# A change to a kernel

A Trainium2 kernel in raw Bass. Each change is traced through the code before it is run; then its result is given, and at the end why.

## The inputs

From the reference program:

~~~python
kernel_name = 'mk_flamingo_gated_d2_seqx_r8_696e46'
~~~

The reference program's inputs, by name, type and shape:

~~~text
x: float32 [4, 256, 256]
ctx_1024: float32 [4, 256, 128]
g_xattn: float32 [2]
g_ffn: float32 [2]
L0_xattn_Wq: float32 [128, 128]
L0_xattn_bq: float32 [128]
L0_xattn_Wk: float32 [128, 128]
L0_xattn_bk: float32 [128]
L0_ffn_w_gate_up: float32 [2048, 256]
L0_ffn_w_proj: float32 [256, 1024]
L1_xattn_in_proj_w: float32 [256, 128]
L1_xattn_conv_w: float32 [256, 4]
L1_xattn_conv_b: float32 [256]
L1_xattn_x_proj_w: float32 [40, 256]
L1_xattn_dt_proj_w: float32 [256, 8]
L1_xattn_dt_proj_b: float32 [256]
L1_xattn_A_log: float32 [256, 16]
L1_xattn_D: float32 [256]
L1_ffn_router_weight: float32 [256, 64]
L1_ffn_gate_proj: float32 [64, 256, 96]
L1_ffn_up_proj: float32 [64, 256, 96]
L1_ffn_down_proj: float32 [64, 96, 256]
~~~

## The kernel

This version passes the check below. Parts that the changes do not touch are left out, as marked.

~~~python
from contextlib import ExitStack
import numpy as np
import concourse.bass as bass
from concourse import mybir
ALU = mybir.AluOpType
ACT = mybir.ActivationFunctionType
AX = mybir.AxisListType
F32 = mybir.dt.float32
BF16 = mybir.dt.bfloat16
F16 = mybir.dt.float16
F32R = mybir.dt.float32r
I16 = mybir.dt.int16
I32 = mybir.dt.int32
P = 128
B, L, D, C = 4, 256, 256, 128
TOK = B * L
NT = TOK // P
# ... lines 18 to 20 left out
DI, DS, DR, DC = 256, 16, 8, 4
XD = DR + 2 * DS
# ... lines 23 to 34 left out
LN_EPS = 1e-5
# ... lines 36 to 44 left out
STEPS = PHASES * DS
# ... lines 46 to 50 left out
def load_of_C(q):
    return q % (DS // 2) + (DS // 2) * (q // DS)
def silus_before(f):
    return sum(1 if g in ON_DVE else 2 for g in range(f))
class Semaphores:
    def __init__(self, sem):
# ... lines 57 to 68 left out
        self.delta_sb = sem("delta_sb")
# ... lines 70 to 74 left out
        self.sum_ok = sem("sum_ok")
        self.y_sb = sem("y_sb")
        self.moe_ready = sem("moe_ready")
        self.r_w = sem("r_w")
        self.xn_sb = sem("xn_sb")
        self.ld_routed = sem("ld_routed")
        self.m_y_ps = sem("m_y_ps")
        self.cb_out = sem("cb_out")
        self.st_out = sem("st_out")
        self.c_fix = sem("c_fix")
        self.c_ident = sem("c_ident")
        self.ln_stats = sem("ln_stats")
        self.ln_v = sem("ln_v")
        self.ln_r = sem("ln_r")
        self.q_cast = sem("q_cast")
        self.q_scales = sem("q_scales")
# ... lines 91 to 96 stand in the diff
        self.du_sb = sem("du_sb")
        self.xm_ps = sem("xm_ps")
        self.acc_ok = sem("acc_ok")
        self.xs_rest = sem("xs_rest")
        self.xs_lo = sem("xs_lo")
        self.scan_ok = sem("scan_ok")
        self.y_turned = sem("y_turned")
        self.last_ok = sem("last_ok")
        self.hsq_ok = sem("hsq_ok")
        self.ss_sb = sem("ss_sb")
        self.rms_ok = sem("rms_ok")
        self.r_mask = sem("r_mask")
        self.r_topsum = sem("r_topsum")
        self.m_idx = sem("m_idx")
        self.m_ye = sem("m_ye")
        self.idx_ok = sem("idx_ok")
# ... lines 113 to 124 left out
        self.en_max = sem("en_max")
# ... lines 126 to 129 left out
        self.sp_exp = sem("sp_exp")
# ... lines 131 to 153 left out
        self.en_ps = sem("en_ps")
        self.att_n = sem("att_n")
        self.x1_sb = sem("x1_sb")
# ... lines 157 to 181 left out
def build(nc, x, ctx_in, g_xattn, g_ffn, Wq, bq, Wk, bk, w_gate_up, w_proj, in_proj_w, conv_w, conv_b,
          x_proj_w, dt_proj_w, dt_proj_b, A_log, D_skip, router_w, gate_proj, up_proj, down_proj, out):
    with ExitStack() as stack:
        def sb(name, shape, dt=F32):
            return stack.enter_context(nc.sbuf_tensor(name, shape, dt))
        def sem(name):
            return stack.enter_context(nc.semaphore(name))
        bank = [stack.enter_context(nc.psum_tensor(f"bank{i}", [P, 512], F32)) for i in range(8)]
        bc_rows = nc.dram_tensor("bc_rows", [2 * DS, TOK], F32, kind="Internal").ap()
        routed = nc.dram_tensor("routed", [TOK, XW], F32, kind="Internal").ap()
        sums = nc.dram_tensor("sums", [NACC * AROWS, D], F32, kind="Internal").ap()
        x_res = sb("x_res", [P, NT, D])
# ... lines 194 to 204 left out
        tg = sb("tg", [P, 4])
        A_sb = sb("A_sb", [P, 2, DS])
        u = sb("u", [P, 2, TOK])
        xin = sb("xin", [P, 2, B, L + DC - 1])
        skip_diag = part(xin[:, 0, 0, 0:1], (P, 2), (1, P), offset=TOK)
        delta = sb("delta", [P, 2, TOK])
        du = sb("du", [P, 2, TOK])
        bc_buf = sb("bc_buf", [P, 4, TOK])
        Bbc, Cbc = bc_buf[:, 0:2], bc_buf[:, 2:4]
        ctx_sb = part(Bbc[:, 0, 0:1], (C, NT), (1, C))
        w_small = part(Bbc[:, 1, 0:1], (C, 2), (1, C))
        wq_sb = part(Bbc[:, 1, 0:1], (C, 2), (1, C), offset=2 * C)
        xp_sb = Bbc[0:XD, 1, 4 * C:4 * C + DI]
        vec_rows = Bbc[0:8, 1, 7 * C:8 * C]
        dtw_sb = part(Bbc[:, 1, 0:1], (DR, 2), (1, DR), offset=6 * C)
# ... lines 220 to 233 left out
        att = wguT[:, :, :].rearrange("p a b -> p (a b)").bitcast(F32).rearrange("p (j m) -> p j m", m=L)
        xdbl = part(wpT[0:XR, 0, 0:1], (1, TOK))
        attT = ffn[:, 0:4].rearrange("p a (b m) -> p (a b) m", m=L)
# ... lines 237 to 242 left out
        C_all = part(arena[:, 0:1], (512, DS), (1, 512))
# ... lines 244 to 250 left out
        q_cols = (slice(0, 16 * D), slice(16 * D, NQ))
# ... lines 252 to 255 left out
        q_groups = (slice(0, 16 * D // GROUP), slice(16 * D // GROUP, NG))
# ... lines 257 to 259 left out
        mv = sb("mv", [P, NT, 2])
        ssum = sb("ssum", [P, NT])
        rstd = sb("rstd", [P, NT])
        nmax = sb("nmax", [P, NT])
# ... lines 264 to 291 left out
        d0, u0, s0 = delta[:, 0, 0:1], du[:, 0, 0:1], xs[:, 0, 0, :].bitcast(F32)
# ... lines 293 to 334 left out
        acc_rows = [v.rearrange(tiles, d=D) for v in (delta[:, :, :], du[:, :, :], u[:, :, :], Bbc)]
# ... lines 336 to 347 left out
        halves = range(2)
        xn = [xw[:, j, 0:D] for j in range(NT)]
        def of_step(k):
            phase, n = k // DS, k % DS
            th, h = phase // 2, phase % 2
            return th, h, n, slice(th * 512, th * 512 + 512)
        @block.sync
        def _(sp):
            sp.dma_start(ctx_sb[:, :, :], ctx_in.rearrange("b (h p) c -> p (b h) c", p=P)).then_inc(s.ld_ctx, 16)
            sp.dma_start(w_small[:, :, :], in_proj_w.rearrange("(h p) d -> p h d", p=P)).then_inc(s.ld_inproj, 16)
            sp.dma_start(x_res[:, :, :], x.rearrange("b (h p) d -> p (b h) d", p=P)).then_inc(s.ld_x, 16)
# ... lines 359 to 369 left out
            sp.dma_start(bc_rows[0:DS], xdbl[DR:DR + DS, :]).then_inc(s.st_bc, 16)
            sp.dma_start(bc_rows[DS:2 * DS], xdbl[B_ROW:B_ROW + DS, :]).then_inc(s.st_bc, 16)
            sp.wait_ge(s.st_bc, 32)
            sp.wait_ge(s.en_ps, NT)
# ... lines 374 to 377 left out
            def b_load(q):
# ... lines 379 to 382 left out
                sp.dma_start(B_buf[q % 3], rows(q, DS)).then_inc(ld_B[q % 2], 16)
            def c_load(q):
# ... lines 385 to 387 left out
                if q >= DS:
                    sp.wait_ge(s.prod_ok, q - DS // 2 + 1)
# ... lines 390 to 402 left out
            for q in range(PAIRS):
# ... lines 404 to 407 left out
                if (q + 2) % DS < DS // 2 and q + 2 < PAIRS:
# ... lines 409 to 413 left out
            for c in range(2):
                t = slice(4 * c, 4 * c + 4)
# ... lines 416 to 438 left out
            for a in range(NACC):
                for k in others[a::NACC]:
                    sp.wait_ge(m_scatter[k], 16 * ROUNDS)
                for q in range(4):
                    sum_load(a, slice(2 * q, 2 * q + 2), ld_comb[4 * a + q])
# ... lines 444 to 446 left out
            sp.wait_ge(s.st_out, 16 * B)
# ... lines 448 to 450 left out
        def _(pool):
# ... lines 452 to 463 left out
            pool.affine_select(out=tri[:, :], in_=ones_b[:, :], compare_op=ALU.is_gt, fill=0.0, base=0,
                               pattern=[[1, P]], channel_multiplier=-1).then_inc(s.c_ident, 1)
            pool.memset(zeros_b[:, :], 0.0).then_inc(s.c_ident, 1)
            pool.iota(spare_row[:, :], [[0, 1]], base=TOK + 1, channel_multiplier=1,
                      allow_small_or_imprecise_dtypes=True).then_inc(s.c_ident, 1)
            others = [k for k in range(NX) if k not in ON_PE]
            for k in range(NX):
                plane = others.index(k) % NACC if k in others else 0
                pool.iota(part(sum_base[:, 0:1], (NX, ROUNDS), offset=k), [[0, ROUNDS]],
                          base=AROWS * plane, channel_multiplier=0, allow_small_or_imprecise_dtypes=True).then_inc(s.c_ident, 1)
            pool.iota(val[:, :, :], [[1, HI], [0, FIRST]], base=0, channel_multiplier=0,
                      allow_small_or_imprecise_dtypes=True).then_inc(s.c_ident, 1)
            pool.iota(row_of[:, :, :], [[1, NT], [0, E]], base=1, channel_multiplier=NT,
                      allow_small_or_imprecise_dtypes=True).then_inc(s.c_ident, 1)
            pool.memset(zero_f[:, :], 0.0).then_inc(s.c_pad, 1)
# ... lines 479 to 486 stand in the diff
            ln_rstd(2)
# ... lines 488 to 495 stand in the diff
                kc, c = k % 2, slice((k // 2) * 512, (k // 2) * 512 + 512)
                pool.wait_ge(s.xs_mid, k + 1)
                pool.tensor_tensor(xs[:, 2, kc, c], xnT[:, kc, c], xs[:, 1, kc, c], ALU.subtract).then_inc(s.xs_lo, 1)
            rest_low(0)
            rest_low(1)
            def product(q):
                pool.wait_ge(ld_C[q % 2], 16 * (load_of_C(q) // 2 + 1))
                pool.wait_ge(s.scan_ok, 2 * q + 2)
                a, b = 2 * (q % 2), 2 * (q % 2) + 2
                f = q // 2
                if f > 0:
                    pool.wait_ge(s.sum_ok, 4 * f - 2 + 2 * (q % 2))
                pool.tensor_tensor(prod[:, a:b, :], hs[:, a:b, :], C_all[:, 2 * (q % 8):2 * (q % 8) + 2, :], ALU.mult).then_inc(s.prod_ok, 1)
            def pool_hidden(f):
                pool.wait_ge(s.silu_ok, silus_before(f + 1))
# ... lines 511 to 513 left out
                pool.tensor_tensor(hT[f % 2], gate_sb, up_sb, ALU.mult).then_inc(s.h_ok, 1)
            def add_square(f):
                pool.wait_ge(s.hsq_ok, f + 1)
                pool.wait_ge(s.acc_ok, f + 2)
                pool.tensor_tensor(acc_sq[:, f // 8, :], acc_sq[:, f // 8, :], hsq[f % 2], ALU.add).then_inc(s.acc_ok, 1)
            def rms(c):
                pool.wait_ge(s.ss_sb, c + 1)
                pool.tensor_tensor(rinv[:, 4 * c:4 * c + 4], ssum[:, 4 * c:4 * c + 4], mhalf[:, 0:4], ALU.pow).then_inc(s.rms_ok, 1)
            for f in range(UNITS - 1):
                product(2 * f)
                if f > 0:
                    add_square(f - 1)
                if f > 0 and f not in ON_DVE:
                    pool_hidden(f)
                if f == 10:
                    rms(0)
                if f in (1, 2):
                    rest_low(f + 1)
# ... lines 532 to 540 stand in the diff
            product(PAIRS - 2)
            rms(1)
            ln_rstd(3)
            def weights(c):
                t = slice(4 * c, 4 * c + 4)
                pool.wait_ge(s.r_mask, c + 1)
                pool.wait_ge(s.r_exp, 4 * c + 4)
                pool.tensor_tensor(xw[:, t, D:XW], prob[:, t, :], mask_b[:, t, :], ALU.mult).then_inc(s.r_w, 1)
            def share(c):
                t = slice(4 * c, 4 * c + 4)
                pool.wait_ge(s.r_w, 2 * c + 1)
                pool.wait_ge(s.r_topsum, 2 * c + 2)
                pool.tensor_tensor(xw[:, t, D:XW], xw[:, t, D:XW], part(rasum[:, 4 * c:4 * c + 1], (1, 4), (0, E)), ALU.mult).then_inc(s.r_w, 1)
            ln_rstd(4, (0,))
            weights(0)
            ln_rstd(4, (1,))
# ... lines 557 to 568 left out
            def scatter(e):
# ... lines 570 to 574 left out
                pool.indirect_dma_start(out=sums, out_offset=bass.IndirectOffsetOnAxis(ap=idx2[:, k, 1:2], axis=0),
                                        in_=ye[:, k, :], in_offset=None, compute_op=ALU.add).then_inc(m_scatter[k], 16)
# ... lines 577 to 582 left out
                if e + NX < E:
                    gather(e + NX)
            for k in range(NX):
                if k not in ON_PE:
                    pool.wait_ge(m_scatter[k], 16 * ROUNDS)
                pool.wait_ge(m_gather[k], 16 * ROUNDS)
        @block.scalar
        def _(act):
            act.dma_start(xp_sb, x_proj_w).then_inc(s.ld_ssmw, 16)
            act.dma_start(dtw_sb, dt_proj_w.rearrange("(h p) r -> p h r", p=P)).then_inc(s.ld_ssmw, 16)
            act.dma_start(conv_sb[:, :, :], conv_w.rearrange("(h p) k -> p h k", p=P)).then_inc(s.ld_cols, 16)
            act.dma_start(A_sb[:, :, :], A_log.rearrange("(h p) n -> p h n", p=P)).then_inc(s.ld_cols, 16)
            for k, v in enumerate((conv_b, dt_proj_b, D_skip)):
                act.dma_start(vec_rows[2 * k:2 * k + 2, :], v.rearrange("(h p) -> h p", p=P)).then_inc(s.ld_ssmw, 16)
            for k, v in enumerate((bq, bk)):
                act.dma_start(vec_rows[6 + k:7 + k, :], v.rearrange("(a p) -> a p", a=1)).then_inc(s.ld_ssmw, 16)
# ... lines 599 to 604 stand in the diff
                act.activation(xin[:, k // 2, 2 * (k % 2):2 * (k % 2) + 2, DC - 1:], bank[(5, 6, 7, 0)[k]][:, :].rearrange("p (b l) -> p b l", l=L),
                               ACT.Copy).then_inc(s.xin_sb, 1)
            act.wait_ge(s.wT_ps, 2)
            act.wait_ge(s.c_pad, 2)
            for dst, n, src in ((0, DR, 0), (DR, DS, DR + DS)):
                act.activation(xprojT[:, :, dst:dst + n], part(bank[2][:, 0:1], (XD, 2), (1, n), offset=DI + src), ACT.Copy)
            act.activation(xprojT[:, :, B_ROW:B_ROW + DS], part(bank[2][:, 0:1], (XD, 2), (1, DS), offset=DI + DR), ACT.Copy).then_inc(s.wT_sb, 1)
            act.wait_ge(s.wT_ps, 3)
            act.activation(dtT[:, :], bank[3][0:DR, 0:DI], ACT.Copy).then_inc(s.wT_sb, 1)
            act.activation(cols[:, :], bank[3][:, DI:DI + 8], ACT.Copy).then_inc(s.wT_sb, 1)
            act.wait_ge(s.wT_ps, 4)
            act.activation(wqkT[:, :, :], part(bank[4][:, 0:1], (C, 2), (1, C)), ACT.Copy).then_inc(s.wT_sb, 1)
            act.wait_ge(s.ld_cols, NCOLS)
            act.activation(tg[:, :], gates[:, :], ACT.Tanh).then_inc(s.tg_sb, 1)
            act.activation(A_sb[:, :, :], A_sb[:, :, :], ACT.Exp).then_inc(s.Aneg, 1)
            act.wait_ge(s.Aneg, 1)
            act.activation(A_sb[:, :, :], A_sb[:, :, :], ACT.Copy, scale=-1.0).then_inc(s.Aneg, 1)
            act.wait_ge(s.ld_quant, 16)
            act.activation(q_abs[:, q_cols[0]], q_raw[:, q_cols[0]], ACT.Abs).then_inc(s.q_cast, 1)
            for k in range(4):
                act.wait_ge(s.qk_ps, k + 1)
                act.activation((qT, kT)[k // 2][:, (k % 2) * 512:(k % 2) * 512 + 512], bank[1 + k][:, :], ACT.Identity,
                               bias=cols[:, 6 + k // 2:7 + k // 2]).then_inc(s.qk_sb, 1)
            act.wait_ge(s.ld_quant2, 16)
            act.activation(q_abs[:, q_cols[1]], q_raw[:, q_cols[1]], ACT.Abs).then_inc(s.q_cast, 1)
            for k in range(4):
# ... lines 631 to 637 stand in the diff
                act.wait_ge(s.conv, 4 * h + 4)
                act.activation(u[:, h, :], u[:, h, :], ACT.Silu).then_inc(s.u_sb, 1)
            for c in range(2):
                for j in range(4 * c, 4 * c + 4):
                    act.wait_ge(s.att_r, 1)
                    act.activation(att[:, j, :], att[:, j, :], ACT.Copy, scale=rasum[:, j:j + 1]).then_inc(s.att_n, 1)
                act.wait_ge(s.xd_ps, c + 1)
                act.activation(xdbl[:, c * 512:(c + 1) * 512], bank[5 + c][0:XR, :], ACT.Copy).then_inc(s.xd_sb, 1)
            def signs(part2):
                act.activation(q_sign[:, q_cols[part2]], q_raw[:, q_cols[part2]], ACT.Sign).then_inc(s.q_cast, 1)
            signs(0)
            for b in range(B):
                act.wait_ge(s.attT_ps, b + 1)
                act.activation(attT[:, 2 * b:2 * b + 2, :], bank[1 + b][:, :].rearrange("p (a m) -> p a m", m=L), ACT.Copy).then_inc(s.attT_sb, 1)
            def normalised_rows(c):
                act.wait_ge(s.nmr_ok, c + 1)
                for j in range(4 * c, 4 * c + 4):
                    act.activation(xn[j], x_res[:, j, :], ACT.Identity, bias=nmr[:, j:j + 1], scale=rstd[:, j:j + 1]).then_inc(s.xn_sb, 1)
            for k in range(4):
                h, c = k // 2, k % 2
                act.wait_ge(s.dt_ps, k + 1)
# ... lines 659 to 667 stand in the diff
                act.wait_ge(s.sp_exp, h + 1)
                act.activation(Cbc[:, h, :], delta[:, h, :], ACT.Ln, bias=1.0).then_inc(s.sp_ln, 1)
            for h in halves:
                act.activation(skip_diag[:, h, :], ident[:, :], ACT.Copy, scale=cols[:, 4 + h:5 + h]).then_inc(s.skip_ok, 1)
            normalised_rows(1)
            def keep_quantised(k):
                act.wait_ge(s.quantT_ps, k + 1)
                src = bank[(5, 6, 7, 0)[k]][:, :].bitcast(BF16).rearrange("p (k a m) -> p k a m", k=2, m=P)
                dst = part(wguT[:, 0, 0:1], (2 * H, 2), (P, 4), (1, P), offset=k * 4 * P)
                act.activation(dst, src, ACT.Copy).then_inc(s.quantT_sb, 1)
            def keep_high(k):
                kc, c = k % 2, slice((k // 2) * 512, (k // 2) * 512 + 512)
                act.wait_ge(s.xn2T_ps, k + 1)
                act.wait_ge(s.q_step, 8)
                act.activation(xs[:, 0, kc, c], bank[1 + k][:, :], ACT.Copy).then_inc(s.xs_hi, 1)
            def keep_middle(k):
                kc, c = k % 2, slice((k // 2) * 512, (k // 2) * 512 + 512)
                act.wait_ge(s.xs_rest, k + 1)
                act.activation(xs[:, 1, kc, c], xnT[:, kc, c], ACT.Copy).then_inc(s.xs_mid, 1)
            def keep_du(p):
                act.wait_ge(s.dBu_ok, DS * p)
                if p == 1:
                    act.wait_ge(s.du_sb, 2)
                act.activation(bank[5][:, :], du[:, p % 2, (p // 2) * 512:(p // 2) * 512 + 512], ACT.Copy).then_inc(s.du_ps, 1)
            def keep_project_weights(k):
                act.wait_ge(s.quantT_ps, 5 + k)
                act.wait_ge(s.st_bc, 32)
                act.activation(wpT[:, :, k * P:k * P + P], bank[1 + k][:, :].bitcast(BF16).rearrange("p (a m) -> p a m", m=P), ACT.Copy).then_inc(s.wpT_sb, 1)
            for k in range(4):
                keep_high(k)
# ... lines 698 to 707 stand in the diff
                               part(delta[:, h, 0:1], (L, 2), (1, L - 1), offset=th * 512 + 1),
                               ACT.Exp, scale=A_sb[:, h, n:n + 1]).then_inc(s.dA_ok, 1)
            def keep_y(p):
                act.wait_ge(s.sum_ok, DS * (p + 1))
                act.activation(y_buf[:, p % 2, (p // 2) * 512:(p // 2) * 512 + 512], bank[3][:, :], ACT.Copy).then_inc(s.y_sb, 1)
            def keep_projection():
                for k in range(2):
                    act.wait_ge(s.proj_ok, 8)
                    act.activation(xw[:, 2 * k:2 * k + 2, 0:D], bank[1 + k][:, :].rearrange("p (a m) -> p a m", m=D), ACT.Copy).then_inc(s.po_copy, 1)
            def square(f):
                act.wait_ge(s.h_ok, f + 1)
                if f > 1:
                    act.wait_ge(s.acc_ok, f + 1)
                act.activation(hsq[f % 2], hT[f % 2], ACT.Square).then_inc(s.hsq_ok, 1)
            decay(0)
            decay(1)
# ... lines 724 to 758 left out
            def gate_z(c):
                act.wait_ge(s.nmr_ok, c + 3)
                for j in (4 * c, 4 * c + 2, 4 * c + 1, 4 * c + 3):
                    act.activation(xnT[:, j % 2, (j // 2) * L:(j // 2) * L + L], x_res[:, j, :], ACT.Silu,
                                   bias=nmr[:, j:j + 1], scale=rstd[:, j:j + 1]).then_inc(s.z_sb, 1)
# ... lines 764 to 768 left out
            for c in range(2):
                act.wait_ge(s.r_sub, c + 1)
                for j in range(4 * c, 4 * c + 4):
                    act.activation(prob[:, j, :], bank[1 + c][:, (j % 4) * E:(j % 4) * E + E], ACT.Exp, bias=nmax[:, j:j + 1],
                                   scale=rstd[:, j:j + 1]).then_inc(s.r_exp, 1)
                act.wait_ge(s.nmr_ok, 5 + c)
                for j in range(4 * c, 4 * c + 4):
                    act.wait_ge(s.x3_ps, j + 1)
                    act.activation(xn[j], x3_of(j), ACT.Identity, bias=nmr[:, j:j + 1], scale=rstd[:, j:j + 1]).then_inc(s.xn_sb, 1)
            for q, k in enumerate((5, 4, 0, 3)):
                act.activation(x_res[:, 2 * q:2 * q + 2, :], bank[k][:, :].rearrange("p (j d) -> p j d", d=D), ACT.Copy).then_inc(s.x3_sb, 1)
# ... lines 780 to 817 left out
        def _(pe):
# ... lines 819 to 825 left out
            for h in halves:
# ... lines 827 to 833 left out
            for h in halves:
                ins = pe.transpose(bank[2][:, DI + h * XD:DI + h * XD + XD], xp_sb[:, h * P:h * P + P], ident[0:XD, 0:XD])
            ins.then_inc(s.wT_ps, 1)
            for h in halves:
# ... lines 838 to 841 left out
            for h in halves:
                ins = pe.transpose(bank[4][:, h * P:h * P + P], wq_sb[:, h, :], ident[:, :])
            ins.then_inc(s.wT_ps, 1)
            def transpose_tokens(n, banks, done, halves=(0, 1)):
                for c in halves:
# ... lines 847 to 857 left out
            for j in range(NT):
                b = j // 2
                pe.matmul(bank[1 + b][:, (j % 2) * L:(j % 2) * L + L], qT[:, j * P:j * P + P], kT[:, b * L:b * L + L],
                          start=True, stop=True).then_inc(s.en_ps, 1)
            for c in range(2):
                pe.wait_ge(s.xn1T_sb, c + 1)
                for h in halves:
# ... lines 865 to 867 left out
            for b in range(B):
                for kh in halves:
                    for qh in halves:
                        pe.wait_ge(s.att_n, 2 * b + qh + 1)
                        ins = pe.transpose(bank[1 + b][:, kh * L + qh * P:kh * L + qh * P + P], att[:, 2 * b + qh, kh * P:kh * P + P], ident[:, :])
# ... lines 873 to 876 left out
                pe.matmul(bank[(7, 0, 5, 6)[k]][:, :], dtT[:, (k // 2) * P:(k // 2) * P + P], xdbl[0:DR, (k % 2) * 512:(k % 2) * 512 + 512],
                          start=True, stop=True).then_inc(s.dt_ps, 1)
            for j in range(NT):
                b = j // 2
                pe.wait_ge(s.attT_sb, b + 1)
                for kh in halves:
                    ins = pe.matmul(bank[1 + b][:, (j % 2) * L:(j % 2) * L + L], xnT[:, kh, j * P:j * P + P], attT[:, 2 * b + kh, :],
                                    start=kh == 0, stop=kh == 1)
                ins.then_inc(s.xm_ps, 1)
            pe.wait_ge(s.sp_relu, 4)
            pe.wait_ge(s.c_ident, 2)
            pe.wait_ge(s.q_step, 8)
            qv = q_r[:, q_cols[0]].rearrange("p (c d) -> p c d", d=D)
            for k in range(4):
                dst = bank[(5, 6, 7, 0)[k]][:, :].bitcast(BF16).rearrange("p (a m) -> p a m", m=P)
                for kc in range(2):
# ... lines 893 to 899 stand in the diff
            for k in range(2):
                pe.wait_ge(s.xs_rest, k + 1)
                dst = bank[1 + k][:, :].bitcast(BF16).rearrange("p (a m) -> p a m", m=P)
                for c in range(HC):
                    ins = pe.transpose(dst[:, c, :], pv[:, k, c * P:c * P + P], ident_b[:, :])
                ins.then_inc(s.quantT_ps, 1)
            def sum_state(a, first=False):
                for t in range(4):
                    ins = pe.matmul(bank[3][:, t * P:t * P + P], prod[:, a, t * P:t * P + P], ident[:, :], start=first and t == 0, stop=False,
                                    is_transpose=True, skip_group_check=True)
                ins.then_inc(s.sum_ok, 1)
            def sum_early(f):
                if f % 4 == 0 and f > 0:
                    pe.wait_ge(s.y_sb, f // 4)
                pe.wait_ge(s.prod_ok, 2 * f + 1)
# ... lines 915 to 989 left out
            def turn_x2(c):
# ... lines 991 to 993 left out
                for kc in range(2):
                    for j in range(4 * c, 4 * c + 4):
                        pe.wait_ge(s.x2_sb, j + 1)
                        ins = pe.transpose(bank[6 + kc][:, (j % 4) * P:(j % 4) * P + P], x_res[:, j, kc * P:kc * P + P], ident[:, :])
# ... lines 998 to 1013 left out
            def logits_of_y(c):
                pe.wait_ge(s.y2_sb, 2 * c + 2)
                for j in range(4 * c, 4 * c + 4):
                    for h in halves:
# ... lines 1018 to 1020 left out
            def add_y(c):
                for j in range(4 * c, 4 * c + 4):
                    for h in halves:
# ... lines 1024 to 1031 left out
            def turn_y(c):
                pe.wait_ge(s.y_sb, 4)
                pe.wait_ge(s.xn4T_sb, 4 * c)
                for h in halves:
# ... lines 1036 to 1134 left out
            with pe.Fori(1, ROUNDS - 1) as i:
                pe_experts(i)
            pe_experts(ROUNDS - 1, last=True)
            down(NX - 2, RING - 2, E - 2)
            turn_hidden(NX - 1, E - 1)
            down(NX - 1, RING - 1, E - 1)
            for k in range(2):
                place_of_step(k, ROUNDS)
            pe.wait_ge(s.m_oh, 1 + 3 * E // 2 - 3)
            place(0, range(8))
            pe.wait_ge(s.m_oh, 1 + 3 * E // 2)
            for q in range(4):
                place(1, (2 * q, 2 * q + 1))
        @block.vector
        def _(dve):
            def normalise(n, c):
# ... lines 1151 to 1168 stand in the diff
                dve.scalar_tensor_tensor(out=nmr[:, t], in0=mv[:, t, 0], scalar=-1.0, in1=rstd[:, t], op0=ALU.mult, op1=ALU.mult).then_inc(s.nmr_ok, 1)
            for b in range(2):
                dve.wait_ge(s.ctxT_ps, b + 1)
                dve.tensor_copy(ctxT[:, b * 512:(b + 1) * 512], bank[b][:, :]).then_inc(s.ctxT_sb, 1)
            dve.wait_ge(s.wT_ps, 1)
            dve.tensor_copy(inprojT[:, :], bank[5][:, 0:DI]).then_inc(s.ctxT_sb, 1)
            dve.wait_ge(s.ld_x, 16)
            statistics(1)
            normalise(1, 0)
            normalise(1, 1)
            dve.wait_ge(s.ld_cols, 16 * 4)
            dve.wait_ge(s.wT_sb, 3)
            def convolve(h):
                dve.wait_ge(s.xin_sb, 2 * h + 2)
                ub = u[:, h, :].rearrange("p (b l) -> p b l", l=L)
                for k in range(DC):
                    src = xin[:, h, :, k:k + L]
                    if k == 0:
                        dve.tensor_scalar(ub, src, conv_sb[:, h, 0:1], cols[:, h:h + 1], ALU.mult, ALU.add).then_inc(s.conv, 1)
                    else:
                        dve.wait_ge(s.conv, 4 * h + k)
                        dve.scalar_tensor_tensor(out=ub, in0=src, scalar=conv_sb[:, h, k:k + 1], in1=ub, op0=ALU.mult, op1=ALU.add).then_inc(s.conv, 1)
            def scales(part2):
                g = q_groups[part2]
                dve.wait_ge(s.q_cast, part2 + 1)
                dve.tensor_reduce(q_sum[:, g], qg[:, g, :], AX.X, ALU.add).then_inc(s.q_scales, 1)
                dve.wait_ge(s.q_scales, 2 * part2 + 1)
                dve.tensor_scalar(q_scale[:, g, :], part(q_sum[:, g.start:g.start + 1], (1, g.stop - g.start), (0, 2)), 1.0 / GROUP, 1e-8, ALU.mult, ALU.max).then_inc(s.q_scales, 1)
            def rest_and_mask(part2):
                t, g = q_cols[part2], q_groups[part2]
                dve.wait_ge(s.q_scales, 2 * part2 + 2)
                dve.tensor_tensor(v_pairs[:, g], over_group(part2), q_pairs[:, g], ALU.subtract).then_inc(s.q_step, 1)
                dve.wait_ge(s.q_step, 2 * part2 + 1)
                dve.tensor_tensor(q_m[:, t], q_v[:, t], q_abs[:, t], ALU.is_lt).then_inc(s.q_step, 1)
            def restored(part2):
                t = q_cols[part2]
                dve.wait_ge(s.q_step, 2 * part2 + 2)
                dve.tensor_tensor(q_v[:, t], q_v[:, t], q_abs[:, t], ALU.add).then_inc(s.q_step, 1)
            def quantised(part2):
                t = q_cols[part2]
                dve.wait_ge(s.q_cast, part2 + 3)
                dve.wait_ge(s.q_step, 6)
                dve.tensor_tensor(q_sign[:, t], q_sign[:, t], q_m[:, t], ALU.mult).then_inc(s.q_step, 1)
                dve.wait_ge(s.q_step, 2 * part2 + 7)
# ... lines 1213 to 1221 stand in the diff
            dve.reciprocal(rasum[:, :], asum[:, :]).then_inc(s.att_r, 1)
            rest_and_mask(0)
            rest_and_mask(1)
# ... lines 1225 to 1253 stand in the diff
                kc, c = k % 2, slice((k // 2) * 512, (k // 2) * 512 + 512)
                dve.wait_ge(s.xs_hi, k + 1)
                dve.tensor_tensor(xnT[:, kc, c], bank[1 + k][:, :], xs[:, 0, kc, c], ALU.subtract).then_inc(s.xs_rest, 1)
            dve.wait_ge(s.quantT_sb, 1)
            dve.wait_ge(s.u_sb, 1)
            dve.wait_ge(s.delta_sb, 1)
            dve.tensor_tensor(bank[5][:, :], delta[:, 0, 0:512], u[:, 0, 0:512], ALU.mult).then_inc(s.du_ps, 1)
            dve.wait_ge(s.quantT_sb, 2)
            def mean_squares(c, src):
                dve.wait_ge(s.ss_ps, c + 1)
                dve.tensor_scalar(ssum[:, 4 * c:4 * c + 4], src[:, 0:4], 1.0 / H, RMS_EPS, ALU.mult, ALU.add).then_inc(s.ss_sb, 1)
            def state(k):
                th, h, n, t = of_step(k)
                x, q = bank[(6, 4)[k % 2]], k // 2
                if k % DS == 0:
                    dve.wait_ge(s.du_ps, k // DS + 1)
# ... lines 1270 to 1272 left out
                dve.tensor_tensor(x[:, :], bank[5][:, :], B_buf[q % 3][:, k % 2, :], ALU.mult).then_inc(s.dBu_ok, 1)
# ... lines 1274 to 1277 left out
                dve.tensor_tensor_scan(hs[:, k % 4, :], dA[:, k % 3, :], x[:, :], 0.0, ALU.mult, ALU.add).then_inc(s.scan_ok, 1)
            def hidden(f):
# ... lines 1280 to 1283 left out
                dve.tensor_tensor(hT[f % 2], gate_sb, bank[0][:, :], ALU.mult).then_inc(s.h_ok, 1)
            for f in range(UNITS):
# ... lines 1286 to 1293 left out
                if f == 9:
                    mean_squares(0, bank[1])
                    dve.wait_ge(s.lg_ps, 1)
                    dve.tensor_tensor(router_sb[:, :, :], router_sb[:, :, :], part(bank[2][:, 0:1], (0, 2), (1, E)), ALU.subtract).then_inc(s.coef_ok, 1)
            def coefficient(c, n):
                dve.wait_ge(s.rms_ok, c + 1)
                if c == 0:
                    dve.wait_ge(s.po_copy, 2)
                else:
                    dve.wait_ge(s.proj_ok, UNITS)
                dve.tensor_scalar(coef[:, 4 * c:4 * c + 4], rinv[:, 4 * c:4 * c + 4], tg[:, 2:3], None, ALU.mult).then_inc(s.coef_ok, 1)
                dve.wait_ge(s.coef_ok, n)
            def x2(c):
                for j in range(4 * c, 4 * c + 4):
                    dve.scalar_tensor_tensor(out=x_res[:, j, :], in0=xn[j] if c == 0 else bank[1 + j // 2 - 2][:, (j % 2) * D:(j % 2) * D + D], scalar=coef[:, j:j + 1], in1=x_res[:, j, :], op0=ALU.mult, op1=ALU.add).then_inc(s.x2_sb, 1)
            def half_statistics(n, c, source, ready):
                for j in range(4 * c, 4 * c + 4):
                    dve.wait_ge(ready, j + 1 if source is x2_of else (j | 1) + 1)
                    dve.bn_stats(stats[:, j, :], source(j)).then_inc(s.ln_stats, 1)
# ... lines 1313 to 1318 stand in the diff
            dve.wait_ge(s.scan_ok, STEPS)
            dve.wait_ge(s.sum_ok, 4 * (UNITS - 1))
            dve.tensor_tensor(prod[:, 2:4, :], hs[:, 2:4, :], C_all[:, DS - 2:DS, :], ALU.mult).then_inc(s.last_ok, 1)
            mean_squares(1, bank[7])
            coefficient(0, 2)
            x2(0)
            half_statistics(3, 0, x2_of, s.x2_sb)
            coefficient(1, 3)
            x2(1)
            mean_over_deviation(3, 0)
            half_statistics(3, 1, x2_of, s.x2_sb)
            dve.tensor_reduce(d_e[:, :], ident[:, :].rearrange("p (a b) -> p b a", b=GE), AX.X, ALU.add).then_inc(s.diag_ok, 1)
            dve.tensor_reduce(d_hi[:, :], ident[:, :].rearrange("p (a b) -> p a b", b=GE), AX.X, ALU.add).then_inc(s.diag_ok, 1)
            dve.wait_ge(s.diag_ok, 2)
            dve.tensor_copy(d_eh[:, :], d_e[:, :]).then_inc(s.diag_ok, 1)
            def gated(c, h):
                dve.wait_ge(s.y_turned, 2 * c + h + 1)
                dve.wait_ge(s.z_sb, 4 * c + 2 * h + 2)
                c2 = slice(c * 512, c * 512 + 512)
                dve.scalar_tensor_tensor(out=u[:, h, c2], in0=y_of(c, h), scalar=tg[:, 1:2], in1=xnT[:, h, c2], op0=ALU.mult, op1=ALU.mult).then_inc(s.y2_sb, 1)
            gated(0, 0)
            mean_over_deviation(3, 1)
# ... lines 1341 to 1343 left out
            def select(c):
                t = slice(4 * c, 4 * c + 4)
# ... lines 1346 to 1354 left out
                dve.tensor_scalar(pos[:, t, :], rep[:, t, :], 0.5 * TAKEN, 4096.0, ALU.is_ge, ALU.mult).then_inc(s.r_slot, 1)
            def shifts(c):
                t = slice(4 * c, 4 * c + 4)
                mean_over_deviation(4, c)
                dve.scalar_tensor_tensor(out=nmax[:, t], in0=top8[:, t, 0], scalar=-1.0, in1=rstd[:, t], op0=ALU.mult, op1=ALU.mult).then_inc(s.r_sub, 1)
            def top_sum(c):
                t = slice(4 * c, 4 * c + 4)
                dve.wait_ge(s.r_w, 2 * c + 1)
                dve.tensor_reduce(asum[:, t], xw[:, t, D:XW], AX.X, ALU.add).then_inc(s.r_topsum, 1)
# ... lines 1364 to 1372 left out
            dve.tensor_tensor(pos[:, :, :], pos[:, :, :], bank[7][:, :].rearrange("p (j e) -> p j e", e=E), ALU.add).then_inc(s.r_slot, 1)
            dve.wait_ge(s.r_slot, 3)
            dve.tensor_scalar(hi_i, pos_row, 0.125, -3.5 * 0.125, ALU.mult, ALU.add).then_inc(s.r_slot, 1)
# ... lines 1376 to 1378 left out
            dve.scalar_tensor_tensor(out=lo_h, in0=hi_i, scalar=-8.0, in1=pos_row, op0=ALU.mult, op1=ALU.add).then_inc(s.r_slot, 1)
            def match_first():
# ... lines 1381 to 1389 left out
                dve.tensor_tensor(v, v, part(row_of[:, 0, 0:1], (0, LO), (E, NT), (1, FIRST)), ALU.mult).then_inc(s.oh_ok, 1)
# ... lines 1391 to 1395 left out
            def match_lo():
# ... lines 1397 to 1401 left out
                dve.tensor_tensor(v, v, part(row_of[:, 0, 0:1], (0, LO), (E, NT), (1, (g1 - g0) * GE)), ALU.mult).then_inc(s.oh_ok, 1)
            def diagonals(a, steps=(0, 1, 2)):
                g0, g1 = GROUPS[a]
                n, g = g1 - g0, slice(g0, g1)
                if 0 in steps:
                    dve.wait_ge(s.tab_ps, a + 1)
                    dve.tensor_tensor(diag[:, g], bank[6 + a][:, g0 * GE * LO:g1 * GE * LO].rearrange("p (g l e) -> p g l e", g=n, l=LO),
                                      part(d_e[:, 0:1], (0, n), (0, LO), (1, GE)), ALU.mult).then_inc(s.diag_ok, 1)
                if 1 in steps:
                    dve.wait_ge(s.diag_ok, 4 + 3 * a)
                    dve.tensor_reduce(rd[:, g, :], diag[:, g], AX.X, ALU.add).then_inc(s.diag_ok, 1)
                if 2 in steps:
                    dve.wait_ge(s.diag_ok, 5 + 3 * a)
                    dve.tensor_tensor(lexp[:, g], part(rd[:, g0, 0:1], (LO, n), (0, HI), (1, LO)),
                                      part(d_hi[:, 0:1], (0, n), (1, HI), (0, LO)), ALU.mult).then_inc(s.diag_ok, 1)
            def rows(a):
                t = slice(GROUPS[a][0] * GE, GROUPS[a][1] * GE)
                dve.wait_ge(s.idx_ps, a + 1)
                if a == 0:
                    dve.tensor_scalar(idx2[:, :, 0], bank[6][:, 0:NX], -1.0, 0.0, ALU.add, ALU.max).then_inc(s.m_idx, NX)
                dve.tensor_copy(row1[:, t], bank[6 + a][:, t]).then_inc(s.idx_step, 1)
                dve.wait_ge(s.idx_step, 5 * a + 1)
                dve.tensor_scalar(tok_i[:, t], row1[:, t], -1.0, 0.0, ALU.add, ALU.max).then_inc(s.idx_step, 1)
                dve.tensor_scalar(fix[:, t], row1[:, t], 0.0, spare_row[:, 0:1], ALU.is_equal, ALU.mult).then_inc(s.idx_step, 1)
                dve.wait_ge(s.idx_step, 5 * a + 3)
                dve.scalar_tensor_tensor(out=fix[:, t], in0=row1[:, t], scalar=-1.0, in1=fix[:, t], op0=ALU.add, op1=ALU.add).then_inc(s.idx_step, 1)
                dve.wait_ge(s.idx_step, 5 * a + 4)
                dve.tensor_tensor(row_i[:, t], fix[:, t], sum_base[:, t], ALU.add).then_inc(s.idx_step, 1)
# ... lines 1430 to 1443 left out
            def two_parts(b, k, count):
# ... lines 1445 to 1447 left out
                dve.tensor_tensor(lo, y, hi, ALU.subtract).then_inc(s.m_oh, 1)
            def dve_experts(i, first=False, last=False):
                for k in range(NX):
# ... lines 1451 to 1454 left out
                    dve.scalar_tensor_tensor(out=hh[:, k % 2, :], in0=sg[:, k % 2, :], scalar=part(xe[:, k, 0:1], (1, 1), offset=D + e),
                                             in1=of_up(), op0=ALU.mult, op1=ALU.mult).then_inc(s.m_hh, 1)
# ... lines 1457 to 1487 left out
            for q in range(4):
                t = slice(2 * q, 2 * q + 2)
                dve.wait_ge(s.m_placed, E - 2 + q)
                dve.scalar_tensor_tensor(out=res[:, t], in0=bank[4 + q][:, :].rearrange("p (j d) -> p j d", d=D), scalar=tg[:, 3:4], in1=x_res[:, t], op0=ALU.mult, op1=ALU.add).then_inc(s.cb_sum, 1)
            for a in range(NACC):
                for q in range(4):
                    t = slice(2 * q, 2 * q + 2)
                    dve.wait_ge(ld_comb[4 * a + q], 16)
                    dve.wait_ge(s.cb_sum, 4 * a + q + 1)
                    dve.scalar_tensor_tensor(out=res[:, t], in0=acc_rows[a][:, t], scalar=tg[:, 3:4], in1=res[:, t], op0=ALU.mult, op1=ALU.add).then_inc(s.cb_sum if a < NACC - 1 else s.cb_out, 1)
# ... lines 1498 to 1501 left out
def kernel(**inputs):
# ... lines 1503 to 1510 left out
    args.append(nc.dram_tensor("out_x", (B, L, D), F32, kind="ExternalOutput").ap())
# ... lines 1512 to 1514 left out
~~~

## The check

Each version is built for the chip and then run in the instruction-level simulator with its race detector on. The run must end, and the outputs must be finite and agree with the reference within bounds. A version can fail by a data race, a semaphore race, a deadlock, NaN or inf, wrong values, a read of memory that it has not written, or a refusal by the build. The simulator fills memory that was never written with NaN and refuses most reads of bytes that still belong to an earlier tile. The race detector takes semaphore waits and drains, with what follows from them, as order. Queue order serves between TensorE's matmuls and transposes, except in the row-tile case below; on another engine it does not order a compute instruction's write after an earlier compute instruction's read, whatever the distance. It also counts as data races, when nothing orders them, two engines on one PSUM bank and 32-partition quadrant, reads included; two matmuls from different row tiles of one tiling mode into one bank and quadrant; and two Pool instructions in which different Q7 cores both read or both write the same 16 partitions, the cores being counted from each operand's start partition. A wait on an engine's compute instruction covers its earlier compute instructions. Most reads of SBUF or PSUM bytes last written under another tensor's name are refused, padding included.

## Change 1, to the kernel above

~~~diff
--- before.py
+++ after.py
@@ -91,6 +91,8 @@
         self.attT_ps = sem("attT_ps")
         self.att_r = sem("att_r")
         self.sp_c = sem("sp_c")
+        self.sp_one = sem("sp_one")
+        self.delta_second = sem("delta_second")
         self.sp_ln = sem("sp_ln")
         self.sp_relu = sem("sp_relu")
         self.u_sb = sem("u_sb")
@@ -479,8 +481,6 @@
             def ln_rstd(n, chunks=(0, 1)):
                 for c in chunks:
                     t = slice(4 * c, 4 * c + 4)
-                    pool.wait_ge(s.ln_stats, 16 * n - 8 + 8 * c)
-                    pool.tensor_single_scalar(rstd[:, t], mv[:, t, 1], LN_EPS, op=ALU.add).then_inc(s.ln_v, 1)
                     pool.wait_ge(s.ln_v, 2 * n + c - 1)
                     pool.tensor_tensor(rstd[:, t], rstd[:, t], mhalf[:, t], ALU.pow).then_inc(s.ln_r, 1)
             ln_rstd(1)
@@ -488,8 +488,17 @@
             pool.wait_ge(s.xm_ps, NT)
             for th in halves:
                 pool.memset(acc_sq[:, th, :], 0.0).then_inc(s.acc_ok, 1)
+            def second_delta(step):
+                pool.wait_ge(s.sp_c, 2)
+                pool.wait_ge(s.sp_relu, 4)
+                pool.wait_ge(s.sp_ln, 2)
+                if step == 0:
+                    pool.tensor_tensor(Bbc[:, 1, :], du[:, 1, :], Bbc[:, 1, :], ALU.subtract).then_inc(s.delta_second, 1)
+                else:
+                    pool.wait_ge(s.delta_second, 1)
+                    pool.tensor_tensor(delta[:, 1, :], Cbc[:, 1, :], Bbc[:, 1, :], ALU.add).then_inc(s.delta_second, 1)
             def rest_of_du(h, t):
-                pool.wait_ge(s.delta_sb, 2)
+                pool.wait_ge(*((s.delta_sb, 1), (s.delta_second, 2))[h])
                 pool.wait_ge(s.u_sb, 2)
                 pool.tensor_tensor(du[:, h, t], delta[:, h, t], u[:, h, t], ALU.mult).then_inc(s.du_sb, 1)
             def rest_low(k):
@@ -532,9 +541,12 @@
                 product(2 * f + 1)
                 if f == 0:
                     pool_hidden(0)
+                    second_delta(0)
                 if f == 1:
+                    second_delta(1)
+                if f == 2:
                     rest_of_du(1, slice(0, TOK))
-                if f == 2:
+                if f == 4:
                     rest_of_du(0, slice(512, TOK))
             add_square(UNITS - 2)
             add_square(UNITS - 1)
@@ -599,6 +611,7 @@
             for k, v in enumerate((g_xattn, g_ffn)):
                 act.dma_start(gates[:, 2 * k:2 * k + 2], bass.AP(tensor=v.tensor, offset=v.offset, ap=[[0, P], [1, 2]])).then_inc(s.ld_cols, 16)
             NCOLS = 16 * 4
+            act.preload_act_table_set("exp_and_others")
             act.wait_ge(s.c_pad, 1)
             for k in range(4):
                 act.wait_ge(s.xin_ps, k + 1)
@@ -631,7 +644,7 @@
                 act.wait_ge(s.xn1T_ps, k + 1)
                 act.activation(xnT[:, k % 2, (k // 2) * 512:(k // 2) * 512 + 512], bank[(5, 6, 7, 0)[k]][:, :], ACT.Copy).then_inc(s.xn1T_sb, 1)
             for j in range(NT):
-                act.wait_ge(s.en_max, 2 * (j // 2) + 2)
+                act.wait_ge(s.en_max, j // 2 + 1)
                 act.activation(att[:, j, :], bank[1 + j // 2][:, (j % 2) * L:(j % 2) * L + L], ACT.Exp, bias=nmax[:, j:j + 1],
                                accum_out=asum[:, j:j + 1]).then_inc(s.att_exp, 1)
             for h in halves:
@@ -659,9 +672,13 @@
                 src = bank[(7, 0, 5, 6)[k]][:, :]
                 act.activation(delta[:, h, c * 512:c * 512 + 512], src, ACT.Abs, bias=cols[:, 2 + h:3 + h]).then_inc(s.sp_abs, 1)
                 act.activation(du[:, h, c * 512:c * 512 + 512], src, ACT.Relu, bias=cols[:, 2 + h:3 + h]).then_inc(s.sp_relu, 1)
+            act.preload_act_table_set("natural_log_exp_and_others")
             for h in halves:
                 act.wait_ge(s.sp_abs, 2 * h + 2)
                 act.activation(delta[:, h, :], delta[:, h, :], ACT.Exp, scale=-1.0).then_inc(s.sp_exp, 1)
+            for h in halves:
+                act.wait_ge(s.sp_exp, h + 1)
+                act.activation(Bbc[:, h, :], delta[:, h, :], ACT.Identity, bias=1.0).then_inc(s.sp_one, 1)
             signs(1)
             normalised_rows(0)
             for h in halves:
@@ -698,10 +715,12 @@
             keep_quantised(0)
             keep_quantised(1)
             act.wait_ge(s.Aneg, 2)
-            act.wait_ge(s.delta_sb, 2)
+            act.wait_ge(s.delta_sb, 1)
             act.wait_ge(s.reset_ok, 1)
             def decay(k):
                 th, h, n, t = of_step(k)
+                if k == DS:
+                    act.wait_ge(s.delta_second, 2)
                 if k >= 3:
                     act.wait_ge(s.scan_ok, k - 2)
                 act.activation(part(dA[:, k % 3, 0:1], (L, 2), (1, L - 1), offset=1),
@@ -893,7 +912,7 @@
                     for c in range(4):
                         ins = pe.transpose(dst[:, kc * 4 + c, :], qv[:, 4 * k + c, kc * P:kc * P + P], ident_b[:, :])
                 ins.then_inc(s.quantT_ps, 1)
-            pe.wait_ge(s.x1_sb, NT)
+            pe.wait_ge(s.x1_sb, NT // 2)
             transpose_tokens(2, (1, 2, 3, 4), s.xn2T_ps)
             pe.wait_ge(s.q_step, 10)
             pv = q_r[:, q_cols[1]].rearrange("p (c h) -> p c h", h=H)
@@ -1151,18 +1170,23 @@
                 for j in range(4 * c, 4 * c + 4):
                     dve.wait_ge(s.ln_r, 2 * n - 1 + j // 4)
                     dve.tensor_scalar(xn[j], x_res[:, j, :], mv[:, j, 0:1], rstd[:, j:j + 1], ALU.subtract, ALU.mult).then_inc(s.xn_sb, 1)
+            def add_epsilon(n, c):
+                t = slice(4 * c, 4 * c + 4)
+                dve.wait_ge(s.ln_stats, 16 * n - 8 + 8 * c)
+                dve.tensor_single_scalar(rstd[:, t], mv[:, t, 1], LN_EPS, op=ALU.add).then_inc(s.ln_v, 1)
             def statistics(n, update=None, updated=None, chunks=(0, 1)):
                 for c in chunks:
                     if update:
-                        for j in range(4 * c, 4 * c + 4):
-                            update(j)
+                        for b in range(2 * c, 2 * c + 2):
+                            update(b)
                     for j in range(4 * c, 4 * c + 4):
-                        if update:
-                            dve.wait_ge(updated, j + 1)
+                        if updated:
+                            dve.wait_ge(updated, j // 2 + 1)
                         dve.bn_stats(stats[:, j, :], x_res[:, j, :]).then_inc(s.ln_stats, 1)
                     for j in range(4 * c, 4 * c + 4):
                         dve.wait_ge(s.ln_stats, 16 * (n - 1) + 4 * c + j + 1)
                         dve.bn_aggr(mv[:, j, :], stats[:, j, :]).then_inc(s.ln_stats, 1)
+                    add_epsilon(n, c)
             def mean_over_deviation(n, c):
                 t = slice(4 * c, 4 * c + 4)
                 dve.wait_ge(s.ln_r, 2 * n - 1 + c)
@@ -1213,9 +1237,9 @@
                 dve.tensor_tensor(q_r[:, t], q_v[:, t], q_sign[:, t], ALU.mult).then_inc(s.q_step, 1)
             convolve(0)
             scales(0)
-            for j in range(NT):
-                dve.wait_ge(s.en_ps, 2 * (j // 2) + 2)
-                dve.tensor_reduce(nmax[:, j:j + 1], bank[1 + j // 2][:, (j % 2) * L:(j % 2) * L + L], AX.X, ALU.max, negate=True).then_inc(s.en_max, 1)
+            for b in range(B):
+                dve.wait_ge(s.en_ps, 2 * b + 2)
+                dve.tensor_reduce(nmax[:, 2 * b:2 * b + 2], bank[1 + b][:, :].rearrange("p (a m) -> p a m", m=L), AX.X, ALU.max, negate=True).then_inc(s.en_max, 1)
             convolve(1)
             scales(1)
             dve.wait_ge(s.att_exp, NT)
@@ -1225,29 +1249,29 @@
             restored(0)
             restored(1)
             quantised(0)
-            def softplus_rest(h, meanwhile):
-                dve.wait_ge(s.sp_exp, h + 1)
-                dve.tensor_scalar(Bbc[:, h, :], delta[:, h, :], 1.0, None, ALU.add).then_inc(s.sp_c, 1)
-                dve.wait_ge(s.sp_c, 3 * h + 1)
+            def correction(h):
+                dve.wait_ge(s.sp_one, h + 1)
                 dve.scalar_tensor_tensor(out=Bbc[:, h, :], in0=Bbc[:, h, :], scalar=-1.0, in1=delta[:, h, :], op0=ALU.add, op1=ALU.subtract).then_inc(s.sp_c, 1)
-                dve.wait_ge(s.sp_c, 3 * h + 2)
-                dve.wait_ge(s.sp_relu, 2 * h + 2)
-                dve.tensor_tensor(Bbc[:, h, :], du[:, h, :], Bbc[:, h, :], ALU.subtract).then_inc(s.sp_c, 1)
-                meanwhile()
             dve.wait_ge(s.tg_sb, 1)
-            def x1(j):
-                dve.wait_ge(s.xm_ps, 2 * (j // 2) + 2)
-                dve.scalar_tensor_tensor(out=x_res[:, j, :], in0=bank[1 + j // 2][:, (j % 2) * L:(j % 2) * L + L], scalar=tg[:, 0:1],
-                                         in1=x_res[:, j, :], op0=ALU.mult, op1=ALU.add).then_inc(s.x1_sb, 1)
+            def x1(b):
+                dve.wait_ge(s.xm_ps, 2 * b + 2)
+                dve.scalar_tensor_tensor(out=x_res[:, 2 * b:2 * b + 2, :], in0=bank[1 + b][:, :].rearrange("p (a m) -> p a m", m=L), scalar=tg[:, 0:1],
+                                         in1=x_res[:, 2 * b:2 * b + 2, :], op0=ALU.mult, op1=ALU.add).then_inc(s.x1_sb, 1)
             statistics(2, x1, s.x1_sb, (0,))
-            softplus_rest(0, lambda: mean_over_deviation(2, 0))
-            statistics(2, x1, s.x1_sb, (1,))
-            softplus_rest(1, lambda: mean_over_deviation(2, 1))
-            for h in halves:
-                dve.wait_ge(s.sp_c, 3 * h + 3)
-                dve.wait_ge(s.sp_ln, h + 1)
-                dve.tensor_tensor(delta[:, h, :], Cbc[:, h, :], Bbc[:, h, :], ALU.add).then_inc(s.delta_sb, 1)
+            correction(0)
+            x1(2)
+            mean_over_deviation(2, 0)
+            x1(3)
+            statistics(2, None, s.x1_sb, (1,))
+            correction(1)
+            dve.wait_ge(s.sp_c, 1)
+            dve.wait_ge(s.sp_relu, 2)
+            dve.tensor_tensor(Bbc[:, 0, :], du[:, 0, :], Bbc[:, 0, :], ALU.subtract).then_inc(s.sp_c, 1)
+            mean_over_deviation(2, 1)
             quantised(1)
+            dve.wait_ge(s.sp_c, 3)
+            dve.wait_ge(s.sp_ln, 1)
+            dve.tensor_tensor(delta[:, 0, :], Cbc[:, 0, :], Bbc[:, 0, :], ALU.add).then_inc(s.delta_sb, 1)
             dve.wait_ge(s.q_step, 10)
             dve.memset(part(dA[:, 0, 0:1], (512, 3), (L, 2), (1, 1)), 0.0).then_inc(s.reset_ok, 1)
             for k in range(4):
@@ -1313,6 +1337,7 @@
                 for j in range(4 * c, 4 * c + 4):
                     dve.wait_ge(s.ln_stats, 16 * (n - 1) + 4 * c + j + 1)
                     dve.bn_aggr(mv[:, j, :], stats[:, j, :]).then_inc(s.ln_stats, 1)
+                add_epsilon(n, c)
             def x2_of(j):
                 return x_res[:, j, :]
             dve.wait_ge(ld_C[1], 16 * (PAIRS // 4))
~~~

### Trace

1. The diff in order.
 - Semaphores `sp_one` and `delta_second` are added.
 - Pool's `ln_rstd` loses its `ln_stats` wait and epsilon add (`ln_v`).
 - Pool gains `second_delta` (Bbc[:,1], delta[:,1]), and `rest_of_du` waits per half.
 - Pool's unit loop places `second_delta(0)` at f=0, `second_delta(1)` at f=1, `rest_of_du(1)` at f=2 and `rest_of_du(0)` at f=4 (formerly 1 and 2 for the last two).
 - ScalarE gains two table preloads, an `en_max` threshold of `j // 2 + 1`, an Identity into Bbc (`sp_one`), and new decay waits.
 - TensorE's `x1_sb` threshold becomes `NT // 2`.
 - VectorE gains `add_epsilon`, per-batch `x1` and per-batch maxima, and a rearranged softplus (`sp_c`, `delta_sb`).

2. Does `ln_v` keep its counts? `add_epsilon(n, c)` increments once per (n, c), after `bn_aggr`, in `statistics` and `half_statistics`. Its wait for n=1, c=0 is `ln_stats` 8, and for c=1 it is 16; four bn_stats plus four bn_aggr per chunk give 8 and 16. Pool waits `2 * n + c - 1`: 1, 2, then 3, 4 for n=2. The write to `rstd` moves to VectorE, and Pool's pow follows through `ln_v`. For n=2, chunk 0 is rewritten after the n=1 `normalise` readers; those are VectorE instructions, ahead of `xn_sb`, which the printed chain through the transposes, attention and `xm_ps` waits covers before `x1`. This closes.

3. Attention maxima: `nmax[:, 2 * b:2 * b + 2]` is a [P,2] output from a [P,2,256] input reduced along X, which matches. `en_max` now reaches 4. ScalarE's threshold for j=0 is 1, for j=3 is 2 and for j=7 is 4. The bank read waits `en_ps` 2, 4, 6, 8. Consistent.

4. `x1(b)`: bank[1+b] holds [P,512], viewed as [P,2,256], against `x_res[:, 2b:2b+2, :]`. `x1_sb` reaches 4, equal to `NT // 2`. In `statistics(2, x1, ..., (0,))` batches 0 and 1 are updated, and `updated` waits for j=0..3 are 1, 1, 2, 2. Then `x1(2)` and `x1(3)` run, and the second call with `update=None` waits 3, 3, 4, 4. `mean_over_deviation(2, 0)` between them waits `ln_r` 3, which Pool gives from `ln_v` 3. Closed.

5. Softplus: ScalarE writes Bbc[:,h] as delta+1 after `sp_exp` h+1. Who last used those bytes? They staged ctx, in_proj, Wq and x_proj; their TensorE readers precede the `wT_ps` and `dt_ps` increments ScalarE has already waited on. `correction(h)` waits `sp_one` h+1, which also covers Exp. `sp_c` goes 1 (h=0), 2 (h=1), then 3 for the half-0 subtraction, and the final add waits 3 and `sp_ln` 1. `delta_sb` then ends at 1. The printed waits on it are all 1: VectorE, decay and `rest_of_du(0)`.

6. Pool's second half: `second_delta(0)` waits `sp_c` 2, `sp_relu` 4 and `sp_ln` 2. Both corrections and the Ln reads of delta[:,1] are therefore complete before delta[:,1] is written. Step 1 waits `delta_second` 1, so its read of Bbc[:,1] follows its producer. All operands are SBUF, elementwise, on the same partitions. `rest_of_du(1)` waits `delta_second` 2. The operands are legal and the values ordered.

7. decay(16) is the first step with h=1: `of_step(16)` gives phase 1, th=0, h=1. It waits `delta_second` 2, which Pool issues at f=1 after product(3). product(3) needs `scan_ok` 8, that is, states 0..7 only, all half 0. No cycle there.

8. Next, the moved `rest_of_du(0, slice(512, TOK))`. Each call increments `du_sb` once, so `du_sb` reaches 2 only at the second call. Who waits on it? `keep_du(p)`: `if p == 1: act.wait_ge(s.du_sb, 2)`, then a copy into bank[5] with `du_ps` +1. `keep_du` is unchanged. Does any scan state behind that wait stand ahead of Pool's second call?

9. Sizes: TOK=1024 in column blocks of 512 with two halves gives four phases of DS=16 steps, as `of_step` shows. A pair q is two steps, and unit f performs product(2f) and product(2f+1), so f=0..3 covers steps 0..15 and f=4 covers steps 16..19.

10. Old trip: `rest_of_du(1)` came after product(3) and `rest_of_du(0)` after product(5), which needs `scan_ok` 12. All of that lies in phase 0, so `du_sb` 2 arrived before step 16.

11. New trip, f=2: product(4) and product(5) need `scan_ok` 10 and 12; `rest_of_du(1)` sets `du_sb` 1. At f=3, product(7) needs 16: states 0..15 run on `du_ps` 1, given by VectorE's own multiplication. At f=4, `product(8)` executes `pool.wait_ge(s.scan_ok, 2 * q + 2)` = 18, so it needs states 16 and 17.

12. State 16: `if k % DS == 0: dve.wait_ge(s.du_ps, k // DS + 1)` = 2. The printed increments of `du_ps` are VectorE's one and those of `keep_du`. Could another call give the second? `keep_du(2)` waits `dBu_ok` 32 and `keep_du(3)` 48, neither reachable before state 16; p=0 would not load du[:,1]. So `keep_du(1)` must, and it waits `du_sb` 2.

13. `du_sb` 2 is issued by Pool after product(9) in f=4, behind product(8) on the same queue. The Trainium skill states the GpSimdE queue is strict FIFO, so the later call cannot overtake the waiting product. The cycle is: product(8) → state(16/17) → `du_ps` 2 → `keep_du(1)` → `du_sb` 2 → `rest_of_du(0)` → product(8). VectorE, ScalarE and Pool all stop, with `scan_ok` at 16 and `du_sb` at 1.

14. Remaining: the two table preloads name sets that hold exp and tanh, and exp and ln. Where `keep_du` is called is left out, but no place for the call removes the wait inside it.

15. Weighing: the arithmetic and the new softplus ordering close; the moved half-0 product of delta and u makes a wait cycle fixed by counts, independent of timing. The forecast is a hang as phase 1 of the scan begins, before any output exists.

Verdict before the run: it deadlocks (chance of passing: 4 in 100).

### Result

The version deadlocked.

~~~text
DeadlockException: Deadlock detected!
simulate(): machine quiescent with 6 timeline(s) still parked — deadlock:
  Core 0: PL waits for DVE, DVE waits for ACT, ACT waits for PL.
  The program has branches, so an instruction said to be still to come may never run.
  Core 0: PL is stuck at I-448 (EventSemaphore, just before kernel.py:517): scan_ok (Sem147) is 16 and must be >= 18. DVE I-3923 (TensorScalarPtr, kernel.py:1302) would add 1, but comes 3 instructions after I-3918, where DVE is stuck; 47 more instructions would add to it.
  Core 0: DVE is stuck at I-3918 (EventSemaphore, just before kernel.py:1297): du_ps (Sem115) is 1 and must be >= 2. ACT I-1279 (Activation, kernel.py:708) would add 1, but ACT is stuck at it; 2 more instructions would add to it.
  Core 0: ACT is stuck at I-1279 (Activation, kernel.py:708): du_sb (Sem142) is 1 and must be >= 2. PL I-463 (TensorTensor, kernel.py:503) would add 1, but comes 9 instructions after I-448, where PL is stuck.
  Core 0: SP is stuck at I-115 (DMACopy, kernel.py:385): dBu_ok (Sem116) is 16 and must be >= 18. DVE I-3919 (TensorTensor, kernel.py:1297) would add 1, but comes 1 instruction after I-3918, where DVE is stuck; 47 more instructions would add to it.
  Core 0: PE is stuck at I-2158 (EventSemaphore, just before kernel.py:927): y_sb (Sem119) is 0 and must be >= 1. ACT I-1293 (Activation, kernel.py:731) would add 1, but comes 10 instructions after I-1279, where ACT is stuck; 3 more instructions would add to it.
~~~

## Trying a fix

Step 13 found this cycle: Pool waits at `product(8)` for `scan_ok` 18 with 16 reached, VectorE waits for `du_ps` 2, and ScalarE waits in `keep_du(1)` for `du_sb` 2, which `rest_of_du(0, ...)` gives only at `f == 4`. That call has to precede `product(8)`.

~~~diff
--- before.py
+++ after.py
@@ -547,5 +547,5 @@
                 if f == 2:
                     rest_of_du(1, slice(0, TOK))
-                if f == 4:
+                if f == 3:
                     rest_of_du(0, slice(512, TOK))
             add_square(UNITS - 2)
~~~

At the end of f=3 Pool has needed only `scan_ok` 16, all of phase 0, and the failing run shows it getting past that point. Its `delta_sb` 1 and `u_sb` 2 waits are met, so `du_sb` reaches 2 and `keep_du(1)` releases state 16. No count or operand changes. The remaining risk is a later race over buffers whose placement is left out, which the hang could have hidden; it weighs little. Chance of passing: 90 in 100.

The patched version passed the check.

The run confirms that the call after `product(7)` leaves no deadlock and no race in the simulator; the patched version was not run on a chip. It cures the fault and keeps half of the delay: the call comes one unit later than before the change, not two. Another place is `keep_du`: phase 1 reads only `du[:, 1, 0:512]`, so its wait could ask for 1 if phase 2 asked for 2.

## Why change 1 failed

The deciding rule is a wait cycle through in-order queues: a call cannot supply a count for which an earlier instruction on its own queue is indirectly waiting. It comes from the code and the message; the Trainium skill's PSUM page calls the GpSimdE queue strict FIFO. Before the change the second call followed `product(5)`, which needs only `scan_ok` 12. A chip would hang on the same unsatisfiable waits; not run there.

The trace in hindsight. The forecast was right. Steps 11 to 13 decided it, and they hold. Step 5's count of the `delta_sb` waits holds: VectorE's wait for the first product and decay's are 1, and `rest_of_du(0)` takes `(s.delta_sb, 1)`. Step 5's claim on the staged bytes' readers rests partly on left-out TensorE lines. So does the chain that step 2 calls printed: the body of `transpose_tokens`, with any wait on `xn_sb`, is left out. Step 14 rightly left the place of the `keep_du` call open; the message settles that ScalarE stops inside it. The failing run alone does not prove steps 2 to 6, but the patched version keeps those lines and passed. The trace named no second fault, and the run showed none.

To carry over. When a producer call is moved later among in-order Pool work, check every unchanged wait on its semaphore by count, and whether a wait now ahead of the call depends on what that consumer releases.
